# A change to a kernel

A Trainium2 kernel in raw Bass. Each change is traced through the code before it is run; then its result is given, and at the end why.

## The inputs

From the reference program:

~~~python
kernel_name = 'mk_decoder_preln_d1_seqx_r4_7512d7'
~~~

The reference program's inputs, by name, type and shape:

~~~text
x: float32 [1, 2048, 256]
ctx_1024: float32 [1, 1601, 256]
L0_attn_W1_q: float32 [64, 512]
L0_attn_W2_q: float32 [64, 512]
L0_attn_W1_k: float32 [64, 256]
L0_attn_W2_k: float32 [64, 256]
L0_attn_Wv: float32 [256, 256]
L0_attn_bv: float32 [256]
L0_attn_Wo: float32 [256, 256]
L0_attn_bo: float32 [256]
L0_xattn_Wq: float32 [256, 256]
L0_xattn_Wk: float32 [256, 256]
L0_xattn_Wv: float32 [256, 256]
L0_xattn_Wo: float32 [256, 256]
L0_xattn_bo: float32 [256]
L0_ffn_gate_query: float32 [16, 256]
L0_ffn_log_temp: float32 []
L0_ffn_w1: float32 [16, 256, 1024]
L0_ffn_b1: float32 [16, 1024]
L0_ffn_w2: float32 [16, 1024, 256]
L0_ffn_b2: float32 [16, 256]
~~~

## The kernel

This version passes the check below. Parts that the changes do not touch are left out, as marked.

~~~python
from contextlib import ExitStack
import concourse.bass as bass
import numpy as np
from concourse import mybir
F32 = mybir.dt.float32
BF16 = mybir.dt.bfloat16
U32 = mybir.dt.uint32
I32 = mybir.dt.int32
ALU = mybir.AluOpType
ACT = mybir.ActivationFunctionType
AX_X = mybir.AxisListType.X
P = 128
T = 2048
D = 256
DK = D // P
S = 1601
H = 16
DH = D // H
VW = DH + 1
VB = H * VW + (32 - VW)
VP = 288
NC = 6
TB = T // P
TILE = 512
NT = T // TILE
BPT = TILE // P
SB = -(-S // P)
SP = 1604
ST = -(-S // TILE)
E = 16
CAP = 64
FF = 1024
NSLOT = 8
NCH = P // E
CHUNK = T // NCH
NB1 = 5
NONES = 8
NG4 = 4 * NT
KEYS = [(0, 401), (401, 400), (801, 400), (1201, 400)]
EPS = 1e-5
SINK_ITERS = 6
LSCALE = 6.0 ** -0.5
BF16_ONES = float(np.array([0x3F803F80], np.uint32).view(np.float32)[0])
FIRST_PAIRS = [(0, 1), (0, 2), (0, 3)]
OTHER_PAIRS = [(2, 3), (3, 1), (1, 2)]
Q_SLOTS = (0, 1, 0, 1, 2, 0)
K_SLOTS = (0, 0, 1, 1, 0, 2)
NS = len(Q_SLOTS)
W = dict(hungry=0.714, fed=0.0083, act_near=0.2211, max=3.7538, max_ahead=0.0147, max_from=72.59, max_end=8.352,
# ... lines 50 to 52 left out
def build_plan():
    quads, first = [], {}
    for kind in ("self", "cross"):
# ... lines 56 to 63 left out
    def load_x(kind, j):
        use = [(b, len(owner) + b - BPT * j) for b in range(BPT * j, BPT * j + BPT)]
        for b, u in use:
            owner.append((kind, b))
            loads_of[kind, b] = u
        return use
    def prep(j):
        use = load_x("prep", j)
        s = [("x_load", "prep", b, u) for b, u in use] + [("stats", "prep", b, u) for b, u in use] + [("carry", j)]
        for n, (b, u) in enumerate(use):
            s += [("norm", "prep", b, u)]
            if n >= 2:
                s += [("project", use[n - 2][0])]
            s += [("x_turn", "prep", b, u)]
        return s + [("project", use[-2][0]), ("project", use[-1][0])] + [("carry_out", j)] * (j < NT - 1)
# ... lines 79 to 93 left out
    def query(j):
        use = load_x("query", j)
        s = [("x_load", "query", b, u) for b, u in use] + [("stats", "query", b, u) for b, u in use]
        for b, u in use:
            s += [("norm", "query", b, u), ("x_turn", "query", b, u)]
        return s + [("x_query", j, m) for m in range(DK)]
# ... lines 100 to 132 left out
    LAG, LAND, SWITCH = 0.15, 2.3, 0.11
# ... lines 134 to 136 left out
    split_no = {s: n for n, s in enumerate(in_order)}
    def self_share(n):
        kind, j, g, i, _ = quads[n]
        return 1.0 - max(0, i - BPT * j) / BPT if kind == "self" else 1.0
    def work(step, by):
        kind = step[0]
# ... lines 143 to 208 left out
        if kind in ("carry", "carry_out"):
# ... lines 210 to 212 left out
            if kind == "carry_out":
                before = [("x_turn", loads_of["prep", BPT * step[1] + BPT - 1])]
            return [("DVE", 0.12, before, step, LAG)]
        if kind == "project":
            b = step[1]
            return [("PE", 2.3, [("x_turn", loads_of["prep", b]), ("carry", b // BPT)] + bank, ("proj_pe", b), LAG),
                    (by, 0.92, [("proj_pe", b), ("lines", b // BPT - 1, 0)], ("proj", b), LAG)]
        if kind == "lines":
            _, j, part = step
            before = [("proj", b) for b in range(BPT * j, BPT * j + BPT)] if part == 0 else []
            if part == 1:
                return [("DVE", 3.4, [], ("lines_n2", j), LAG), ("POOL", 2.0, [("lines_n2", j)], step, LAG)]
            if part == 2:
                before = [("line_turn_pe", BPT * j - 1), ("lines", j, 1)] + [("slots", 0), ("slots_q",)] * (j == 1)
            return [("DVE", (3.7, 0.0, 5.0)[part], before, step, LAG)]
        if kind == "slots":
            return [("ACT", 2.4, [("lines", 0, 2)], ("slots_q",), LAG), ("DVE", 1.9, [("lines", 0, 2)], step, LAG)]
        if kind == "slot_turn":
            _, b, side = step
            return [("PE", 0.6, [("slots", 0), ("slots_q",)] + bank, ("slot_pe", b, side), LAG),
                    (by, 1.08, [("slot_pe", b, side)], ("slot_in", b, side), LAG)]
        if kind == "line_turn":
            b = step[1]
            return [("PE", 0.5, [("lines", b // BPT, 2)] + bank, ("line_turn_pe", b), LAG),
                    (by, 0.8 if by == "ACT" else 0.57, [("line_turn_pe", b), ("line_stored", b - 4)], ("line_turn", b), LAG),
                    ("SP", 0.6, [("line_turn", b)], ("line_asked", b), 0.0),
                    ("DMA", 1.0, [("line_asked", b)], ("line_stored", b), LAND)]
# ... lines 240 to 246 left out
        if kind in ("ctx_k", "x_query"):
# ... lines 248 to 269 left out
                before += [("ctx_v_pe", SB - 1)]
            if step[1] == 3:
                before += [("line_stored", b) for b in range(TB - BPT, TB)]
            return [("SP", 2.8, before, ("keys_asked", step[1]), 0.0),
                    ("DMA", 10.0, [("keys_asked", step[1])], ("keys", step[1]), LAND)]
        if kind == "ones":
            before = [("parts_stored", split_no["ctx_k", ST - 1, m]) for m in range(DK)] if step[1] >= 3 else []
            return [("POOL", 1.9, before, step, LAG)]
        if kind == "o_turn":
            _, what, b, u = step
            n = first[what, b // BPT, 3] + (BPT * (b // BPT + 1) if what == "self" else SB) - 1
            return [("PE", 0.45, [("evac", n)] + bank, ("turned", what, b), LAG),
                    ("DVE", 0.75, [("turned", what, b)], ("o_turn", u), LAG)]
# ... lines 283 to 296 left out
        if kind in ("qm_load", "qx_load"):
# ... lines 298 to 323 left out
    G_STEPS = ("ctx_k", "ctx_v", "x_turn", "project", "line_turn", "o_turn", "a_turn", "out_proj", "x_query", "max",
               "shift_turn", "gate", "bias_row", "slot_turn")
    EITHER = ("ctx_k", "x_query", "ctx_v", "x_turn", "project", "line_turn", "a_turn", "gate", "slot_turn")
# ... lines 327 to 336 left out
    for u in range(4 * 12):
        at["xn_stored", u] = 0.0
    def place(step, free, by="DVE"):
        here, then, new = dict(free), [], {}
        shape = "columns" if step[0] in ("pv", "max") else "whole"
        if step[0] == "scores":
            shape = "rows" if quads[step[1]][0] == "self" else "columns"
        for engine, us, before, event, lag in work(step, by):
# ... lines 345 to 364 left out
    def weight(name, step):
        if name in ("scores", "pv"):
            return W["hungry"] if free["ACT"] - free["PE"] < W["act_near"] else W["fed"]
        if name == "max":
            want = (done["pv"] - W["max_from"]) / (n_quads - W["max_end"] - W["max_from"])
            return W["max"] if done["max"] < want * len(max_steps) else W["max_ahead"]
        early = ("lines_in", 1, 1) not in at
        if early and name in ("ctx", "lines", "x"):
            return W["early_" + name]
        if name == "x":
            return W["prep"] if ("lines_in", NT - 1, 1) not in at else W["x"]
        return W[name]
# ... lines 377 to 395 left out
        for name, step, got, by, extra in choices:
# ... lines 397 to 408 left out
        _, name, step, (here, then, new), by = best
        free.update(here)
        at.update(new)
        if step[0] in G_STEPS:
# ... lines 413 to 433 left out
def decoder_layer(nc, x, ctx_t, w_self, w_o, w_xq, w_xk, w_xv, w_xo, bv, bo, xbo, gate_t, log_temp, w1, b1, w2, b2, out):
    PLAN, QUADS, G_USE, BY = build_plan()
    n_plan = len(PLAN)
    where = {s: n for n, s in enumerate(PLAN)}
    line_d = nc.dram_tensor("line_d", (2, 3, H * NC, T), BF16, kind="Internal").ap()
    xk_d = nc.dram_tensor("xk_d", (3, D, SP), BF16, kind="Internal").ap()
    xq_d = nc.dram_tensor("xq_d", (3, D, T), BF16, kind="Internal").ap()
    shift_d = nc.dram_tensor("shift_d", (NG4, 3, 4, TILE), BF16, kind="Internal").ap()
    x1_d = nc.dram_tensor("x1_d", (T, D), F32, kind="Internal").ap()
    xn_d = nc.dram_tensor("xn_d", (T, D), F32, kind="Internal").ap()
    affin_d = nc.dram_tensor("affin_d", (T, E), F32, kind="Internal").ap()
    ctx = ExitStack()
    with ctx:
        def sb(name, shape, dt=F32):
            return ctx.enter_context(nc.sbuf_tensor(name, shape, dt))
        def sem(name):
            return ctx.enter_context(nc.semaphore(name))
# ... lines 451 to 470 left out
        lines = even_region[:, 1024:1792].rearrange("p (s h c) -> p s h c", s=8, h=H)
        lines_t = even_region[:, 1792:2560].rearrange("p (s h c) -> p s h c", s=8, h=H)
        line_parts = even_region[:, 2560:3712].bitcast(BF16).rearrange("p (s q n) -> p s q n", s=8, q=3)
        line_n2 = even_region[:, 3712:3840]
        line_rn = even_region[:, 3840:3968]
# ... lines 476 to 508 left out
        xbo_sb = sb("xbo_sb", [P, D])
        ident = sb("ident", [P, P])
        identb = sb("identb", [P, P], BF16)
        half = sb("half", [P, 1])
# ... lines 513 to 570 left out
        ps = [ctx.enter_context(nc.psum_tensor(f"scores{r}", [P, 2, TILE], F32)) for r in range(2)]
        po = ctx.enter_context(nc.psum_tensor("po", [P, TILE], F32))
        pg = [ctx.enter_context(nc.psum_tensor(f"g{r}", [P, TILE], F32)) for r in range(3)]
# ... lines 574 to 577 left out
        g_full = sem("g_full")
        g_free = sem("g_free")
        g_free_act = sem("g_free_act")
        carried = sem("carried")
        raw_read = sem("raw_read")
        bias_col = sem("bias_col")
        lines_n2 = sem("lines_n2")
        lines_rn = sem("lines_rn")
        slots_q = sem("slots_q")
        slots_k = sem("slots_k")
        cast = sem("cast")
        dve_step = sem("dve_step")
        scores_full = sem("scores_full")
        exp_done = sem("exp_done")
# ... lines 592 to 605 left out
        parts_stored = [sem(f"parts_stored{r}") for r in range(2)]
# ... lines 607 to 635 left out
        def g_at(step):
            return G_USE[step]
# ... lines 638 to 642 left out
        G_STEP = list(G_USE)
        def wait_freed(eng, *steps):
            for sm in (g_free, g_free_act):
                counts = [FREED[st][1] for st in steps if FREED[st][0] is sm]
                if counts:
                    eng.wait_ge(sm, max(counts))
        loads = {}
        for st in PLAN:
            if st[0] == "x_load":
                loads[st[3]] = st
        def count_before(test, step):
            return sum(1 for s in PLAN[:where[step]] if test(s))
# ... lines 655 to 666 left out
        for n, (kind, j, g, i, end) in enumerate(QUADS):
# ... lines 668 to 671 left out
        def quad_cols(n):
            kind, j, g, i, _ = QUADS[n]
            off = max(0, i - BPT * j) * P if kind == "self" else 0
            rows = min(P, S - i * P) if kind == "cross" else P
            return off, rows
# ... lines 677 to 679 left out
        NG = len(G_USE)
# ... lines 681 to 689 left out
        TG = {s: NG + n for n, s in enumerate(tail)}
        TF = {s: n_freed["DVE"] + n + 1 for n, s in enumerate(tail)}
        def tail_full(dve, name):
            dve.wait_ge(g_full, TG[name] + 1)
            return pg[TG[name] % 3]
        def tail_bank(pe, name):
            if TG[name] - 3 < NG:
                wait_freed(pe, G_STEP[TG[name] - 3])
            else:
                pe.wait_ge(g_free, TF[name] - 3)
            return pg[TG[name] % 3]
        def load_w1(eng, e):
            s = e % NSLOT
            eng.dma_start(slots[s][:, 0:2048].rearrange("p (k n) -> p k n", k=2),
                          w1[e].rearrange("(k p) n -> p k n", p=P)).then_inc(w1_loaded[s], 16)
        def load_w2(eng, e):
            s = e % NSLOT
            eng.dma_start(slots[s][:, 2048:4096].rearrange("p (k n) -> p k n", k=8),
                          w2[e].rearrange("(k p) n -> p k n", p=P)).then_inc(w2_loaded[s], 16)
        def load_line_side(eng, j, side):
            cols = slice(j * TILE, (j + 1) * TILE)
            slots_of, dst = ((Q_SLOTS, q_line[j % 2]), (K_SLOTS, k_line[:, :, cols]))[side]
            for s, part in enumerate(slots_of):
                src = line_d[side, part, :, cols].rearrange("(a e c) t -> c e a t", e=2, c=NC)
                for e in range(2):
                    eng.dma_start(dst[64 * e + s * NC:64 * e + (s + 1) * NC, :, :],
                                  src[:, e, :, :]).then_inc(lines_loaded[j], 16)
        def copy_to_slots(copy, side):
            for s, part in enumerate((Q_SLOTS, K_SLOTS)[side]):
                src = line_parts.rearrange("p (b s) q (a e c) -> p b s q a e c", s=2, e=2, c=NC)
                dst = slotted.rearrange("p s (b a) c -> p s b a c", b=BPT)
                for e in range(2):
                    c = 64 * e + s * NC
                    last = copy(dst[:, side, :, :, c:c + NC], src[:, :, side, part, :, e, :])
            return last
        block = ctx.enter_context(nc.Block())
        @block.sync
        def _(sp):
# ... lines 728 to 746 left out
            for step in PLAN:
# ... lines 748 to 760 left out
                elif kind in ("ctx_k", "x_query"):
# ... lines 762 to 769 left out
                    else:
                        _, j, m = step
                        dst = xq_d[:, m * P:(m + 1) * P, j * TILE:(j + 1) * TILE]
                        src = parts_q[r]
                    sp.dma_start(dst.rearrange("q p n -> p q n"), src).then_inc(parts_stored[r], 16)
                    n_parts[r] += 1
                elif kind == "keys_load":
                    gi = step[1]
                    for r in range(2):
                        sp.wait_ge(parts_stored[r], 16 * ctx_parts[r])
                    if gi:
                        sp.wait_ge(g_full, max(ctx_users) + 1)
                    if gi == 3:
                        for r in range(4):
# ... lines 784 to 789 left out
                elif kind in ("qm_load", "qx_load"):
                    k = step[1]
                    r = k % 2
                    stored_parts = splits.index(("x_query", k // 4, k % 4 // 2))
                    sp.wait_ge(parts_stored[stored_parts % 2], 16 * (stored_parts // 2 + 1))
                    if k < 2:
                        sp.wait_ge(g_full, g_at(("line_turn", TB - 1)) + 1)
                    elif kind == "qm_load":
                        sp.wait_ge(g_full, g_at(("max", k - 2, BPT - 1, 3, ST - 1)) + 1)
                    else:
                        sp.wait_ge(scores_full, 2 * last_in["cross", (k - 2) // 4, (k - 2) % 4] + 2)
# ... lines 801 to 847 left out
            for r in range(2):
                sp.wait_ge(xn_stored[r], 16 * xn_store_count[r])
            sp.wait_ge(pv_done, len(QUADS))
            for e in range(3, NSLOT):
                load_w1(sp, e)
                load_w2(sp, e)
            def load_b1(i):
                for e in range(2):
                    rows = slice(CAP * e, CAP * (e + 1))
                    sp.dma_start(b1_sb[i % NB1][rows, :], b1[2 * i + e].partition_broadcast(CAP)
                                 ).then_inc(b1_loaded[i % NB1], 16)
# ... lines 859 to 862 left out
            for r in range(2):
                sp.wait_ge(parts_stored[r], 16 * n_parts[r])
            by_parity = b2.rearrange("(i e) d -> e i d", e=2)
            for place, first, last in b2_places:
# ... lines 867 to 872 left out
            def next_w1(i):
                sp.wait_ge(g_free, TF["h", i, 1])
                if i + NB1 < E // 2:
                    load_b1(i + NB1)
                for e in range(2 * i + NSLOT, 2 * i + 2 + NSLOT):
                    load_w1(sp, e)
# ... lines 879 to 888 left out
        def _(pool):
            pool.memset(half[:, :], -0.5).then_inc(const_ready, 1)
            pool.memset(ident[:, :], 0.0).then_inc(const_ready, 1)
            pool.memset(identb[:, :], 0.0).then_inc(const_ready, 1)
            pool.wait_ge(const_ready, 3)
# ... lines 894 to 897 left out
            for step in PLAN:
                kind = step[0]
                if kind == "stats" or (kind == "out_proj" and step[1] == "cross"):
                    u = step[3]
                    pool.wait_ge(var_ready, stat_no[u] + 1)
                    pool.tensor_tensor(rstd[:, u % 4:u % 4 + 1], mv[:, u % 4, 1:2], half[:, 0:1],
                                       ALU.pow).then_inc(rstd_ready, 1)
                elif kind == "bias":
                    u = step[3]
                    if u == biased[0][3]:
                        pool.wait_ge(s_w["rest"], 96)
                        wait_freed(pool, ("bias_row",))
                    pool.wait_ge(x_loaded[u % 4], 16 * (u // 4 + 1))
                    pool.tensor_tensor(xb[:, u % 4, :], xb[:, u % 4, :], (bo_sb if step[1] == "self" else xbo_sb)[:, :],
                                       ALU.add).then_inc(x_biased, 1)
                elif kind == "lines" and step[2] == 1:
                    pool.wait_ge(lines_n2, step[1] + 1)
                    pool.tensor_tensor(line_rn, line_n2, half[:, 0:1].broadcast_to((P, P)), ALU.pow).then_inc(lines_rn, 1)
                elif kind == "ones":
                    if step[1] == 3:
                        pool.wait_ge(g_full, max(ctx_users) + 1)
                        for r in range(2):
                            pool.wait_ge(parts_stored[r], 16 * ctx_parts[r])
                    here = PLAN[:where[step]]
                    if any(t[0] == "stats" for t in here):
                        pool.wait_ge(rstd_ready, sum(1 for t in here if t[0] == "stats" or t[:2] == ("out_proj", "cross")))
                    if any(t[0] == "lines" and t[2] == 1 for t in here):
                        pool.wait_ge(lines_rn, sum(1 for t in here if t[0] == "lines" and t[2] == 1))
                    if any(t[0] == "bias" for t in here):
                        pool.wait_ge(x_biased, sum(1 for t in here if t[0] == "bias"))
                    if any(t[0] == "scores" and t[1] in mask_no for t in here):
                        pool.wait_ge(mask_done, sum(1 for t in here if t[0] == "scores" and t[1] in mask_no))
                    n = H * SP // 2 // NONES
                    pool.memset(cross_region[NS * DH:P, step[1] * n:(step[1] + 1) * n], BF16_ONES).then_inc(k_ones, 1)
# ... lines 932 to 940 left out
            pool.memset(ones[:, :], 1.0).then_inc(const_ready, 1)
            pool.memset(chunk_steps[:, 0:NCH - 1], float(CHUNK)).then_inc(const_ready, 1)
            pool.memset(chunk_steps[:, NCH - 1:NCH], 0.0).then_inc(const_ready, 1)
            pool.wait_ge(const_ready, 8)
# ... lines 945 to 947 left out
            pool.iota(row_no, pattern=[[1, P]], base=0, channel_multiplier=0,
                      allow_small_or_imprecise_dtypes=True).then_inc(const_ready, 1)
            pool.memset(first_half, 1.0).then_inc(const_ready, 1)
            pool.wait_ge(const_ready, 11)
# ... lines 952 to 969 left out
            def gather_x(i):
                pool.indirect_dma_start(
                    x_e[i], None, xn_d, bass.IndirectOffsetOnAxis(idx_gather[:, i:i + 1], 0)).then_inc(gathered[i], 16)
            gather_x(0)
            gather_x(1)
# ... lines 975 to 981 left out
            for i in range(E // 2):
# ... lines 983 to 985 left out
                pool.indirect_dma_start(
                    out, bass.IndirectOffsetOnAxis(idx_scatter[:, i:i + 1], 0), y_e[i], None,
                    compute_op=ALU.add).then_inc(scattered, 16)
            pool.wait_ge(scattered, 16 * (E // 2))
        @block.scalar
        def _(act):
            def full(step):
                act.wait_ge(g_full, g_at(step) + 1)
                return pg[g_at(step) % 3]
# ... lines 995 to 1038 left out
            for step in PLAN:
                if step[0] in ("ctx_k", "x_query"):
                    if BY[step] == "ACT":
# ... lines 1042 to 1046 left out
                        if n >= 2:
                            act.wait_ge(parts_stored[n % 2], 16 * (n // 2))
                        if step[0] == "x_query" and step[1] == 0:
                            act.wait_ge(g_full, g_at(("project", TB - 1)) + 1)
# ... lines 1051 to 1055 left out
                elif step == ("slots", 0):
                    act.wait_ge(lines_split, 1)
                    last = copy_to_slots(act.copy, 0)
                    last.then_inc(slots_q, 1)
                elif step[0] == "scores":
                    _, n, e = step
# ... lines 1062 to 1066 left out
                    act.activation(probs[0:rows, s % 4, :, off:], ps[s % 2][0:rows, :, off:], ACT.Exp,
                                   scale=LSCALE if QUADS[n][0] == "self" else 1.0).then_inc(exp_done, 1)
                elif step[0] == "o_evac":
                    _, which, j, gi, n = step
                    act.wait_ge(pv_done, n + 1)
                    e = evac_no[which, j, gi]
                    if e >= 4:
                        users = [g_at(s) for s in PLAN if s[0] == "o_turn" and s[1] == evacs[e - 4][1]
                                 and s[2] // BPT == evacs[e - 4][2]]
                        act.wait_ge(g_full, max(users) + 1)
                    act.copy(o_sb[:, gi, :], po[:, :]).then_inc(o_free, 1)
                elif step[0] == "weights":
# ... lines 1079 to 1088 left out
            def gelu(i):
                act.wait_ge(h_turned, i + 1)
                if i >= 2:
                    act.wait_ge(g_full, TG["y", i - 2] + 1)
                act.activation(h_t[i % 2], ps[i % 2][:, :, :].rearrange("p a b -> p (a b)"),
                               ACT.Gelu_apprx_tanh).then_inc(gelu_done, 1)
            def y_out(i):
                act.wait_ge(merged, i + 1)
                act.copy(y_e[i], po[:, 0:D]).then_inc(y_ready, 1)
# ... lines 1098 to 1105 left out
        def _(dve):
            steps = [0]
            def link(ins):
                steps[0] += 1
                ins.then_inc(dve_step, 1)
                dve.wait_ge(dve_step, steps[0])
            def full(step):
                dve.wait_ge(g_full, g_at(step) + 1)
                return pg[g_at(step) % 3]
            def block_stats(u):
                r = u % 4
                if u >= 4 and loads[u - 4][1] != "self":
                    dve.wait_ge(xn_ready, norm_no[u - 4] + 1)
                link(dve.bn_stats(bn[:, r, :], xb[:, r, :]))
                link(dve.bn_aggr(mv[:, r, :], bn[:, r, :]))
                dve.tensor_scalar(mv[:, r, 1:2], mv[:, r, 1:2], EPS, None, ALU.add).then_inc(var_ready, 1)
            def split(step, src, parts, n):
                by_act = BY[step] == "ACT"
# ... lines 1124 to 1136 left out
            def parts_free(step):
                n = splits.index(step)
                if n >= 2:
                    dve.wait_ge(parts_stored[n % 2], 16 * (n // 2))
                    dve.wait_ge(parts_ready, n)
                return n % 2
# ... lines 1143 to 1148 left out
            dve.wait_ge(s_w["bv"], 16 * DK)
            dve.tensor_copy(attn_t[:, :, :], bv_col.unsqueeze(2).broadcast_to((P, DK, P))).then_inc(bias_col, 1)
            for step in PLAN:
                kind = step[0]
# ... lines 1153 to 1158 left out
                elif kind == "norm":
# ... lines 1160 to 1169 left out
                    dve.tensor_scalar(xn[:, r, :], xb[:, u % 4, :], mv[:, u % 4, 0:1], rstd[:, u % 4:u % 4 + 1],
                                      ALU.subtract, ALU.mult).then_inc(xn_ready, 1)
                elif kind == "carry":
                    if step[1] == 0:
# ... lines 1174 to 1195 left out
                elif kind == "lines":
# ... lines 1197 to 1219 left out
                        last.then_inc(raw_read, 1)
                        dve.wait_ge(raw_read, j + 1)
                    elif part == 1:
                        link(dve.tensor_tensor(flat, flat, flat_t, ALU.subtract))
                        link(dve.tensor_tensor(flat_t, flat, flat, ALU.mult))
                        link(dve.reduce_sum(line_n2, lines_t.rearrange("p s h c -> p (s h) c"), AX_X))
                        dve.tensor_scalar(line_n2, line_n2, 1e-24, None, ALU.max).then_inc(lines_n2, 1)
                    else:
                        dve.wait_ge(lines_rn, j + 1)
                        if j == 1:
                            dve.wait_ge(slots_q, 1)
                            dve.wait_ge(slots_k, 1)
                        if j >= 2:
                            dve.wait_ge(g_full, g_at(("line_turn", BPT * j - 1)) + 1)
                        link(dve.tensor_tensor(l3, l3, line_rn.unsqueeze(2).broadcast_to((P, 8 * H, NC)), ALU.mult))
# ... lines 1235 to 1247 left out
                elif kind == "bias_row":
                    g = full(step)
                    dve.wait_ge(s_w["rest"], 96)
                    dve.tensor_tensor(bo_sb[:, :], g[:, 0:D], bo_sb[:, :], ALU.add).then_inc(g_free, 1)
                elif kind == "line_turn":
                    b = step[1]
# ... lines 1254 to 1273 left out
                elif kind == "o_turn":
# ... lines 1275 to 1277 left out
                    dve.tensor_tensor(attn[:, :].rearrange("p (h d) -> p h d", h=H), gv[:, :, 0:DH],
                                      rsum[:, :].unsqueeze(2).broadcast_to((P, H, DH)), ALU.mult).then_inc(g_free, 1)
                elif kind == "a_turn":
                    g = full(step)
                    dve.tensor_copy(attn_t[:, :, :], g[:, 0:DK * P].rearrange("p (k n) -> p k n", k=DK)
                                    ).then_inc(g_free, 1)
                elif kind == "out_proj":
                    _, which, b, u = step
                    g = full(step)
                    dve.wait_ge(x_biased, bias_no[u] + 1)
                    dve.tensor_tensor(xb[:, u % 4, :], g[:, 0:D], xb[:, u % 4, :], ALU.add).then_inc(g_free, 1)
                    if which == "cross":
                        wait_freed(dve, step)
# ... lines 1291 to 1302 left out
                elif kind == "shift":
                    k = step[1]
                    if k:
                        dve.wait_ge(g_full, g_at(("shift_turn", k - 1)) + 1)
                    wait_freed(dve, ("max", k, BPT - 1, 3, ST - 1))
                    f0, f1 = shift_f[:, 0, :, :], shift_f[:, 1, :, :]
                    link(dve.reduce_max(f0, mx[:, k % 2, :, :, :], AX_X))
# ... lines 1310 to 1325 left out
            def col_view(ap):
                return ap.rearrange("p b e -> p e b")
            def over_experts(v):
                return v.unsqueeze(2).broadcast_to((P, TB, E))
            def over_blocks(v):
                return v.unsqueeze(1).broadcast_to((P, TB, E))
# ... lines 1332 to 1343 left out
            dve.tensor_copy(same_expert.rearrange("p (c e) -> p c e", e=E),
                            col.unsqueeze(1).broadcast_to((P, NCH, E))).then_inc(same_ready, 1)
            dve.wait_ge(sink_act, 2)
            link(dve.tensor_tensor(sink[:, :, :], sink[:, :, :], over_experts(tmp16[:, 3, :]), ALU.subtract))
# ... lines 1348 to 1350 left out
            dve.wait_ge(g_free, TF["col_turn"])
            dve.tensor_scalar(turned[:, 0, :], ones[0:E, :], turned[:, 1, 0:1], None, ALU.mult).then_inc(router_pe, 1)
            g = tail_full(dve, "col_back")
            dve.tensor_tensor(sink[:, :, :], sink[:, :, :], over_blocks(g[:, 0:E]), ALU.subtract).then_inc(g_free, 1)
            dve.wait_ge(sink_act, 3)
            for it in range(SINK_ITERS):
# ... lines 1357 to 1362 left out
                dve.reciprocal(col, g[:, 0:E]).then_inc(g_free, 1)
                dve.wait_ge(g_free, TF["col_sum", it])
                last = dve.tensor_tensor(affin[:, :, :], affin[:, :, :], over_blocks(col), ALU.mult)
                if it < SINK_ITERS - 1:
# ... lines 1367 to 1377 left out
            for r in range(CAP // 8):
# ... lines 1379 to 1381 left out
                if r < CAP // 8 - 1:
                    link(dve.match_replace(out=chunk_v, in_to_replace=best_v[:, eight], in_values=chunk_v,
                                           imm_value=-1.0))
            dve.tensor_scalar(best_f, best_i, chunk_base, None, ALU.add).then_inc(router_pe, 1)
            g = tail_full(dve, "best_t")
            dve.tensor_copy(best_t, g[0:CAP, 0:P]).then_inc(g_free, 1)
# ... lines 1388 to 1442 left out
            def mark(i):
                if i >= 2:
                    dve.wait_ge(pair_sums, i - 1)
                link(dve.tensor_scalar(marks[i % 2][:, 0:P], ident[:, :], idx_f[:, i:i + 1], None, ALU.mult))
                dve.tensor_scalar(marks[i % 2][:, P:2 * P], row_no, idx_f[:, i:i + 1], None,
                                  ALU.is_equal).then_inc(marked, 1)
            def read_sums(q):
                four = slice(4 * q, 4 * q + 4)
                dve.wait_ge(pair_sums, 4 * q + 4)
                sums = ps[q][:, :, :].rearrange("p a b -> p (a b)").rearrange("p (i n) -> p i n", i=4)
                link(dve.tensor_tensor(mix[:, four, 0:CAP], sums[:, :, 0:CAP],
                                       idx_f[:, four].unsqueeze(2).broadcast_to((P, 4, CAP)), ALU.is_equal))
                dve.scalar_tensor_tensor(out=unused[:, four, :], in0=sums[:, :, P:2 * P], scalar=0.0,
                                         in1=row_no.unsqueeze(1).broadcast_to((P, 4, P)), op0=ALU.is_equal,
                                         op1=ALU.mult).then_inc(sums_read, 1)
            def place_rows():
                dve.wait_ge(sums_read, 2)
                link(dve.reduce_sum(again, mix[:, :, 0:CAP], AX_X))
                link(dve.reduce_max(spare, unused, AX_X))
                link(dve.tensor_scalar(again, again, first_half, None, ALU.subtract))
                link(dve.tensor_scalar(keep, again, -1.0, 1.0, ALU.mult, ALU.add))
                link(dve.tensor_tensor(mix[:, :, CAP:P], ident[:, CAP:P].unsqueeze(1).broadcast_to((P, E // 2, CAP)),
                                       keep.unsqueeze(2).broadcast_to((P, E // 2, CAP)), ALU.mult))
                link(dve.tensor_tensor(spare, spare, idx_f, ALU.subtract))
                link(dve.tensor_tensor(spare, spare, again, ALU.mult))
                dve.tensor_tensor(idx_scatter[:, :], idx_f, spare, ALU.add).then_inc(placed, 1)
            def expert_in(i):
                g = tail_full(dve, ("xe", i))
                dve.tensor_copy(x_et[i % 2], g[:, 0:DK * P].rearrange("p (k n) -> p k n", k=DK)).then_inc(g_free, 1)
            def hidden(i):
                dve.wait_ge(b1_loaded[i % NB1], 32 * (i // NB1 + 1))
                if i >= 2:
                    dve.wait_ge(h_turned, i - 1)
                for f in range(2):
                    g = tail_full(dve, ("h", i, f))
                    dve.tensor_tensor(h_sb[i % 2][:, f * TILE:(f + 1) * TILE], g[:, :],
                                      b1_sb[i % NB1][:, f * TILE:(f + 1) * TILE], ALU.add).then_inc(g_free, 1)
            def expert_out(i):
                dve.wait_ge(gates_gathered[i], 16)
# ... lines 1482 to 1489 left out
                if i >= 2:
                    dve.wait_ge(merged, i - 1)
                dve.tensor_tensor(y_sum[i % 2], g[:, 0:D], b2_sb[i], ALU.add).then_inc(g_free, 1)
            for i in range(4):
                mark(i)
# ... lines 1495 to 1513 left out
        def _(pe):
            def bank(step):
                n = g_at(step)
                if n >= 3:
                    wait_freed(pe, G_STEP[n - 3])
                return pg[n % 3]
# ... lines 1520 to 1565 left out
                    h = 4 * g + a
                    s = 2 * n + a // 2
                    mm = pe.matmul(po[32 * a:32 * a + 32, off:], v[0:rows, i, h * VW:h * VW + 32],
                                   probs[0:rows, s % 4, a % 2, off:], start=(i == 0),
                                   stop=end or (kind == "self" and i >= BPT * j), skip_group_check=off > 0)
                mm.then_inc(pv_done, 1)
            pe.wait_ge(const_ready, 5)
            for step in PLAN:
                kind = step[0]
                if kind == "scores":
                    scores(step[1], step[2])
                elif kind == "pv":
                    values(step[1])
# ... lines 1579 to 1617 left out
                elif kind == "slot_turn":
                    _, b, side = step
                    pe.wait_ge(v_ones, 5)
                    pe.wait_ge(slots_q, 1)
                    pe.wait_ge(slots_k, 1)
                    gb = g[:, :].bitcast(BF16)
# ... lines 1624 to 1677 left out
                    wait_freed(pe, [s for s in PLAN if s[:3] == ("x_turn", "cross", b)][0])
                    c = 1 + (b % BPT) * P
                    for k in range(DK):
                        mm = pe.matmul(g[:, 0:E], xn_t[:, k, c:c + P], gate_sb[:, k, :],
                                       start=(k == 0), stop=(k == DK - 1))
                mm.then_inc(g_full, 1)
            g = tail_bank(pe, "col_turn")
            pe.wait_ge(router_pe, 1)
            pe.transpose(g[0:E, 0:P], tmp16[:, 1, :], ident[:, :]).then_inc(g_full, 1)
            g = tail_bank(pe, "col_back")
            pe.wait_ge(router_pe, 2)
            pe.matmul(g[:, 0:E], turned[:, 0, :], ident[0:E, 0:E], start=True, stop=True).then_inc(g_full, 1)
            pe.wait_ge(const_ready, 6)
            for it in range(SINK_ITERS):
                g = tail_bank(pe, ("col_sum", it))
                pe.wait_ge(router_pe, 3 + it)
                pe.matmul(g[:, 0:E], ones[:, :], tmp16[:, 1, :], start=True, stop=True).then_inc(g_full, 1)
            g = tail_bank(pe, "aff")
            pe.wait_ge(router_pe, 4 + SINK_ITERS)
            pe.transpose(g[:, 0:P], affin_r[:, 0:P], ident[:, :])
            pe.transpose(g[:, P:2 * P], affin_r[:, P:2 * P], ident[:, :]).then_inc(g_full, 1)
            g = tail_bank(pe, "best_t")
            pe.wait_ge(router_pe, 5 + SINK_ITERS)
            pe.transpose(g[0:CAP, 0:P], best_v, ident[:, :]).then_inc(g_full, 1)
            g = tail_bank(pe, "cand_a")
            for c in range(0, NCH, 2):
                mm = pe.matmul(g[0:E, c // 2 * CAP:(c // 2 + 1) * CAP], ident[:, c * E:(c + 1) * E], best_v,
                               start=True, stop=True)
            mm.then_inc(g_full, 1)
            g = tail_bank(pe, "cand_b")
            pe.wait_ge(const_ready, 14)
            pe.wait_ge(g_free, TF["best_t"])
            for c in range(1, NCH, 2):
                mm = pe.matmul(g[0:E, c // 2 * CAP:(c // 2 + 1) * CAP], best_t[:, c * E:(c + 1) * E], mirror,
                               start=True, stop=True)
            mm.then_inc(g_full, 1)
            g = tail_bank(pe, "limit")
            pe.wait_ge(same_ready, 1)
            pe.wait_ge(router_pe, 6 + SINK_ITERS)
            pe.matmul(g[:, 0:8], same_expert[0:E, :], tops[:, CAP - 8:CAP], start=True, stop=True).then_inc(g_full, 1)
            g = tail_bank(pe, "sums")
            pe.wait_ge(const_ready, 16)
            pe.wait_ge(router_pe, 7 + SINK_ITERS)
            pe.matmul(g[:, 0:2], same_expert, counts, start=True, stop=True)
            pe.matmul(g[:, 2:4], chunks_before, counts, start=True, stop=True).then_inc(g_full, 1)
            g = tail_bank(pe, "tops")
            pe.wait_ge(router_pe, 8 + SINK_ITERS)
            pe.matmul(g[0:CAP, 0:E], shifted[0][:, CAP:2 * CAP], same_expert[:, 0:E], start=True, stop=True).then_inc(g_full, 1)
            def expert_in(i):
                g = tail_bank(pe, ("xe", i))
                pe.wait_ge(gathered[i], 16)
                for k in range(DK):
                    mm = pe.transpose(g[:, k * P:(k + 1) * P], x_e[i][:, k * P:(k + 1) * P], ident[:, :])
                mm.then_inc(g_full, 1)
# ... lines 1732 to 1744 left out
            def turn_hidden(i):
                pe.wait_ge(g_free, TF["h", i, 1])
                if i >= 2:
                    pe.wait_ge(gelu_done, i - 1)
                else:
                    pe.wait_ge(sums_read, i + 1)
                pt = ps[i % 2][:, :, :].rearrange("p a b -> p (a b)")
                for f in range(8):
                    mm = pe.transpose(pt[:, f * P:(f + 1) * P], h_sb[i % 2][:, f * P:(f + 1) * P], ident[:, :])
                mm.then_inc(h_turned, 1)
            def expert_out(i):
                g = tail_bank(pe, ("y", i))
                pe.wait_ge(gelu_done, i + 1)
                for n in range(2 * i, 2 * i + 2):
                    pe.wait_ge(w2_loaded[n % NSLOT], 16 * (n // NSLOT + 1))
                for f in range(8):
                    for e in range(2):
                        w = slots[(2 * i + e) % NSLOT][:, 2048:4096].rearrange("p (k n) -> p k n", k=8)
                        mm = pe.matmul(g[CAP * e:CAP * (e + 1), 0:D],
                                       h_t[i % 2][:, f * P + CAP * e:f * P + CAP * (e + 1)], w[:, f, :],
                                       start=(f == 0), stop=(f == 7))
                mm.then_inc(g_full, 1)
            def pair_sum(i):
                pe.wait_ge(marked, i + 1)
                pe.matmul(ps[i // 4][:, i % 4 // 2, i % 2 * 2 * P:(i % 2 + 1) * 2 * P], ones[:, :], marks[i % 2],
                          start=True, stop=True).then_inc(pair_sums, 1)
            def merge(i):
                pe.wait_ge(mixed, i + 1)
                pe.wait_ge(g_free, TF["y", i])
                if i == 0:
                    pe.wait_ge(placed, 1)
                    pe.wait_ge(o_free, len(evacs))
                else:
                    pe.wait_ge(y_ready, i)
                pe.matmul(po[:, 0:D], mix[:, i, :], y_sum[i % 2], start=True, stop=True).then_inc(merged, 1)
            pe.wait_ge(exp_done, 2 * len(QUADS))
            for i in range(4):
                pair_sum(i)
            expert_in(0)
            expert_in(1)
            hidden(0)
            pair_sum(4)
# ... lines 1787 to 1803 left out
def kernel(**inputs):
# ... lines 1805 to 1807 left out
    def turned(name):
        return np.ascontiguousarray(np.asarray(inputs[name]).T)
    def array(name):
        return np.ascontiguousarray(np.asarray(inputs[name]))
# ... lines 1812 to 1833 left out
    args = [nc.dram_tensor(f"in_{n}", a.shape, mybir.dt.from_np(a.dtype), kind="ExternalInput").ap()
            for n, a in layout.items()]
    out = nc.dram_tensor("out", (T, D), F32, kind="ExternalOutput").ap()
# ... lines 1837 to 1840 left out
~~~

## The check

Each version is built for the chip and then run in the instruction-level simulator with its race detector on. The run must end, and the outputs must be finite and agree with the reference within bounds. A version can fail by a data race, a semaphore race, a deadlock, NaN or inf, wrong values, a read of memory that it has not written, or a refusal by the build. The simulator fills memory that was never written with NaN and refuses most reads of bytes that still belong to an earlier tile.

## Change 1, to the kernel above

~~~diff
--- before.py
+++ after.py
@@ -216,21 +216,19 @@
         if kind == "project":
             b = step[1]
             return [("PE", 2.3, [("x_turn", loads_of["prep", b]), ("carry", b // BPT)] + bank, ("proj_pe", b), LAG),
-                    (by, 0.92, [("proj_pe", b), ("lines", b // BPT - 1, 0)], ("proj", b), LAG)]
+                    (by, 0.8 if by == "ACT" else 0.92, [("proj_pe", b), ("lines", b // BPT - 1, 0)], ("proj", b), LAG)]
         if kind == "lines":
             _, j, part = step
             before = [("proj", b) for b in range(BPT * j, BPT * j + BPT)] if part == 0 else []
-            if part == 1:
-                return [("DVE", 3.4, [], ("lines_n2", j), LAG), ("POOL", 2.0, [("lines_n2", j)], step, LAG)]
             if part == 2:
                 before = [("line_turn_pe", BPT * j - 1), ("lines", j, 1)] + [("slots", 0), ("slots_q",)] * (j == 1)
-            return [("DVE", (3.7, 0.0, 5.0)[part], before, step, LAG)]
+            return [("DVE", (3.7, 6.8, 5.0)[part], before, step, LAG)]
         if kind == "slots":
-            return [("ACT", 2.4, [("lines", 0, 2)], ("slots_q",), LAG), ("DVE", 1.9, [("lines", 0, 2)], step, LAG)]
+            return [("ACT", 4.3, [("lines", 0, 2)], ("slots_q",), LAG), ("DVE", 2.7, [("lines", 0, 2)], step, LAG)]
         if kind == "slot_turn":
             _, b, side = step
             return [("PE", 0.6, [("slots", 0), ("slots_q",)] + bank, ("slot_pe", b, side), LAG),
-                    (by, 1.08, [("slot_pe", b, side)], ("slot_in", b, side), LAG)]
+                    (by, 1.05 if by == "ACT" else 0.75, [("slot_pe", b, side)], ("slot_in", b, side), LAG)]
         if kind == "line_turn":
             b = step[1]
             return [("PE", 0.5, [("lines", b // BPT, 2)] + bank, ("line_turn_pe", b), LAG),
@@ -273,7 +271,9 @@
             return [("SP", 2.8, before, ("keys_asked", step[1]), 0.0),
                     ("DMA", 10.0, [("keys_asked", step[1])], ("keys", step[1]), LAND)]
         if kind == "ones":
-            before = [("parts_stored", split_no["ctx_k", ST - 1, m]) for m in range(DK)] if step[1] >= 3 else []
+            before = []
+            if step[1] >= 3:
+                before = [("parts_stored", split_no["ctx_k", ST - 1, m]) for m in range(DK)] + [("ctx_v_pe", SB - 1)]
             return [("POOL", 1.9, before, step, LAG)]
         if kind == "o_turn":
             _, what, b, u = step
@@ -581,8 +581,6 @@
         carried = sem("carried")
         raw_read = sem("raw_read")
         bias_col = sem("bias_col")
-        lines_n2 = sem("lines_n2")
-        lines_rn = sem("lines_rn")
         slots_q = sem("slots_q")
         slots_k = sem("slots_k")
         cast = sem("cast")
@@ -910,9 +908,6 @@
                     pool.wait_ge(x_loaded[u % 4], 16 * (u // 4 + 1))
                     pool.tensor_tensor(xb[:, u % 4, :], xb[:, u % 4, :], (bo_sb if step[1] == "self" else xbo_sb)[:, :],
                                        ALU.add).then_inc(x_biased, 1)
-                elif kind == "lines" and step[2] == 1:
-                    pool.wait_ge(lines_n2, step[1] + 1)
-                    pool.tensor_tensor(line_rn, line_n2, half[:, 0:1].broadcast_to((P, P)), ALU.pow).then_inc(lines_rn, 1)
                 elif kind == "ones":
                     if step[1] == 3:
                         pool.wait_ge(g_full, max(ctx_users) + 1)
@@ -921,8 +916,6 @@
                     here = PLAN[:where[step]]
                     if any(t[0] == "stats" for t in here):
                         pool.wait_ge(rstd_ready, sum(1 for t in here if t[0] == "stats" or t[:2] == ("out_proj", "cross")))
-                    if any(t[0] == "lines" and t[2] == 1 for t in here):
-                        pool.wait_ge(lines_rn, sum(1 for t in here if t[0] == "lines" and t[2] == 1))
                     if any(t[0] == "bias" for t in here):
                         pool.wait_ge(x_biased, sum(1 for t in here if t[0] == "bias"))
                     if any(t[0] == "scores" and t[1] in mask_no for t in here):
@@ -1112,6 +1105,14 @@
             def full(step):
                 dve.wait_ge(g_full, g_at(step) + 1)
                 return pg[g_at(step) % 3]
+            def rsqrt(y, v, t):
+                yi, vi = y.bitcast(I32), v.bitcast(I32)
+                link(dve.tensor_scalar(yi, vi, 1, None, ALU.logical_shift_right))
+                link(dve.tensor_scalar(yi, yi, -1.0, float(0x5F3759DF), ALU.mult, ALU.add))
+                for _ in range(3):
+                    link(dve.tensor_tensor(t, y, y, ALU.mult))
+                    link(dve.scalar_tensor_tensor(out=t, in0=t, scalar=-0.5, in1=v, op0=ALU.mult, op1=ALU.mult))
+                    link(dve.scalar_tensor_tensor(out=y, in0=t, scalar=1.5, in1=y, op0=ALU.add, op1=ALU.mult))
             def block_stats(u):
                 r = u % 4
                 if u >= 4 and loads[u - 4][1] != "self":
@@ -1223,9 +1224,9 @@
                         link(dve.tensor_tensor(flat, flat, flat_t, ALU.subtract))
                         link(dve.tensor_tensor(flat_t, flat, flat, ALU.mult))
                         link(dve.reduce_sum(line_n2, lines_t.rearrange("p s h c -> p (s h) c"), AX_X))
-                        dve.tensor_scalar(line_n2, line_n2, 1e-24, None, ALU.max).then_inc(lines_n2, 1)
+                        link(dve.tensor_scalar(line_n2, line_n2, 1e-24, None, ALU.max))
+                        rsqrt(line_rn, line_n2, flat_t[:, 0:P])
                     else:
-                        dve.wait_ge(lines_rn, j + 1)
                         if j == 1:
                             dve.wait_ge(slots_q, 1)
                             dve.wait_ge(slots_k, 1)
@@ -1569,6 +1570,9 @@
                                    probs[0:rows, s % 4, a % 2, off:], start=(i == 0),
                                    stop=end or (kind == "self" and i >= BPT * j), skip_group_check=off > 0)
                 mm.then_inc(pv_done, 1)
+            def keep_busy(n):
+                for _ in range(n):
+                    pe.matmul(ps[0][:, 0, 0:D], ident[:, :], xbo_sb[:, :], start=True, stop=True)
             pe.wait_ge(const_ready, 5)
             for step in PLAN:
                 kind = step[0]
@@ -1681,21 +1685,28 @@
                         mm = pe.matmul(g[:, 0:E], xn_t[:, k, c:c + P], gate_sb[:, k, :],
                                        start=(k == 0), stop=(k == DK - 1))
                 mm.then_inc(g_full, 1)
+                if kind == "out_proj" and where[step] > where["pv", len(QUADS) - 1]:
+                    keep_busy(3)
+            keep_busy(6)
             g = tail_bank(pe, "col_turn")
             pe.wait_ge(router_pe, 1)
             pe.transpose(g[0:E, 0:P], tmp16[:, 1, :], ident[:, :]).then_inc(g_full, 1)
+            keep_busy(1)
             g = tail_bank(pe, "col_back")
             pe.wait_ge(router_pe, 2)
             pe.matmul(g[:, 0:E], turned[:, 0, :], ident[0:E, 0:E], start=True, stop=True).then_inc(g_full, 1)
             pe.wait_ge(const_ready, 6)
             for it in range(SINK_ITERS):
+                keep_busy(5 if it else 3)
                 g = tail_bank(pe, ("col_sum", it))
                 pe.wait_ge(router_pe, 3 + it)
                 pe.matmul(g[:, 0:E], ones[:, :], tmp16[:, 1, :], start=True, stop=True).then_inc(g_full, 1)
+            keep_busy(2)
             g = tail_bank(pe, "aff")
             pe.wait_ge(router_pe, 4 + SINK_ITERS)
             pe.transpose(g[:, 0:P], affin_r[:, 0:P], ident[:, :])
             pe.transpose(g[:, P:2 * P], affin_r[:, P:2 * P], ident[:, :]).then_inc(g_full, 1)
+            keep_busy(25)
             g = tail_bank(pe, "best_t")
             pe.wait_ge(router_pe, 5 + SINK_ITERS)
             pe.transpose(g[0:CAP, 0:P], best_v, ident[:, :]).then_inc(g_full, 1)
@@ -1711,15 +1722,18 @@
                 mm = pe.matmul(g[0:E, c // 2 * CAP:(c // 2 + 1) * CAP], best_t[:, c * E:(c + 1) * E], mirror,
                                start=True, stop=True)
             mm.then_inc(g_full, 1)
+            keep_busy(15)
             g = tail_bank(pe, "limit")
             pe.wait_ge(same_ready, 1)
             pe.wait_ge(router_pe, 6 + SINK_ITERS)
             pe.matmul(g[:, 0:8], same_expert[0:E, :], tops[:, CAP - 8:CAP], start=True, stop=True).then_inc(g_full, 1)
+            keep_busy(2)
             g = tail_bank(pe, "sums")
             pe.wait_ge(const_ready, 16)
             pe.wait_ge(router_pe, 7 + SINK_ITERS)
             pe.matmul(g[:, 0:2], same_expert, counts, start=True, stop=True)
             pe.matmul(g[:, 2:4], chunks_before, counts, start=True, stop=True).then_inc(g_full, 1)
+            keep_busy(12)
             g = tail_bank(pe, "tops")
             pe.wait_ge(router_pe, 8 + SINK_ITERS)
             pe.matmul(g[0:CAP, 0:E], shifted[0][:, CAP:2 * CAP], same_expert[:, 0:E], start=True, stop=True).then_inc(g_full, 1)
@@ -1777,6 +1791,7 @@
                 else:
                     pe.wait_ge(y_ready, i)
                 pe.matmul(po[:, 0:D], mix[:, i, :], y_sum[i % 2], start=True, stop=True).then_inc(merged, 1)
+            keep_busy(2)
             pe.wait_ge(exp_done, 2 * len(QUADS))
             for i in range(4):
                 pair_sum(i)
~~~

### Trace

1. Hunks in the diff's order.
 - Planner costs: `project`, `slots`, `slot_turn` and `lines` get new times. The `lines` part 1 entry loses its POOL half and becomes one DVE entry of 6.8.
 - Planner `ones`: for `step[1] >= 3` the event `("ctx_v_pe", SB - 1)` joins `before`.
 - Semaphores `lines_n2` and `lines_rn` are removed.
 - Pool: the `lines` branch (writer of `line_rn`) goes, and so does the wait on `lines_rn` in `ones`.
 - DVE: a new `rsqrt(y, v, t)`; part 1 calls it with `line_rn`, `line_n2`, `flat_t[:, 0:P]`; part 2 drops its wait.
 - PE: a new `keep_busy(n)` writes `ps[0][:, 0, 0:D]` from `ident` and `xbo_sb`; it is called after late `out_proj` steps, between router steps, and before `pair_sum(0)`.

2. Planner. Each engine walks `PLAN` in one order, so changed times can change that order. Can this make a wait refer to a later step? `keys_load` for `gi > 0` waits `g_full, max(ctx_users) + 1`, and its planner entry already uses `("ctx_v_pe", SB - 1)`, so the event name exists. Pool's `ones` step 3 carries the same `g_full` wait, which the old planner did not model. The new entry puts the step after those PE steps in the plan, so the order moves toward the runtime wait. The body of `place` that tests `before` is left out. The build could stall if a stream placed `ones` in front of `ctx_v` on the same list; those stream lists are not printed, and nothing printed shows that.

3. Removed semaphores. Printed uses of `lines_n2`: its declaration, Pool's wait, and DVE's `.then_inc(lines_n2, 1)`. Of `lines_rn`: its declaration, Pool's increment, the wait in `ones`, and DVE's wait `j + 1`. The diff removes every one, so no wait is left without its increment. The Pool loop now meets `("lines", j, 1)` and matches no branch, which is harmless.

4. Does `ones` lose an ordering it needed? `pool.memset(cross_region[NS * DH:P, ...])` writes partitions 96 to 127, `n = 16*1604/2/8 = 1604` columns a step. The removed wait was on Pool's own earlier `line_rn` writes, in `even_region`, which that memset does not write. Steps 3 to 7 keep the `ctx_users` and `parts_stored` waits. Steps 0 to 2 have no `ctx_users` or `parts_stored` wait in either version, and the count of `lines` steps ahead of them came from the plan. With the Pool `lines` instruction gone, there is nothing left for that wait to count.

5. Did DVE need `lines_rn` for anything besides `line_rn`? It also implied that earlier Pool work was done. Pool's outputs to DVE have their own semaphores: DVE waits `x_biased, bias_no[u] + 1` in `out_proj`, and `rstd_ready` is Pool's increment for the `rstd` that `norm` reads (that wait lies in left-out lines). The write-after-read on `line_n2` for the next `j` is now DVE against DVE.

6. `rsqrt` ordering. Consecutive DVE instructions are not safe read-after-write without a semaphore; the Trainium skill's VectorE page says the drain does not cover it. Each instruction goes through `link`, which increments `dve_step` and waits for the running count. The clamp `link(dve.tensor_scalar(line_n2, ...ALU.max))` is now linked too. The last instruction, writing `line_rn`, is linked, so part 2's `line_rn.unsqueeze(2)` sees finished data. The number of links is the same Python counter, so added ones keep the count exact: two plus nine per call.

7. Bytes and shapes. `line_n2` is columns 3712:3840 and `line_rn` 3840:3968, each 128 floats; `8 * H = 128` matches. `t` is `flat_t[:, 0:P]`, 128 floats in the squares' buffer of 768 columns. Are the squares still wanted? Their only reader in part 1 is `reduce_sum(line_n2, lines_t...)`, linked before the clamp. Part 2 starts from `l3` and `line_rn`, and its next printed line does not read the squares. The rest of part 2 is left out, but the old contents there were squares of the lines, which no further step of a normalisation needs. First reads: `yi` is written by the shift before being read, `t` by `y*y` before use. No unwritten read occurs.

8. Arithmetic for real values. Take `v = 1.0`, bits 0x3F800000. The shift gives 0x1FC00000. Logical shifts act on raw bits, and `v` is positive through the clamp at 1e-24. Next, `-x + 0x5F3759DF` goes through fp32 for int32 operands, exact only below 2^24, as the skill states. At 1.6e9 the spacing is 128, so the seed moves by some tens of units in 2^23, a relative change near 1e-5. The seed is about 0.966. Newton: `t = y*y`, then `(t * -0.5) * v`, then `(t + 1.5) * y`. Three rounds take a 3.4% error to about 2e-3, 5e-6 and rounding level. At `v = 1e-24`, `y` is 1e12 and `y*y` is 1e24, finite. The keyword form of `scalar_tensor_tensor` is the one `read_sums` uses. Operands are SBUF and start on the same partition, so no quadrant mismatch arises.

9. `keep_busy` operands. `ident` is [128,128] fp32 and `xbo_sb` [128,256] fp32; output [128,256] fp32 is 1024 bytes, inside one 2 KiB bank of `ps[0]`. A legal matmul with `start=True`. Is `xbo_sb` loaded? Pool waits `s_w["rest"], 96` and then reads it in the cross bias; DVE's `bias_row` also waits 96 before its `g_free` increment. PE waits for that bank release before later users of it, so a late PE read is ordered behind the load. No printed line writes `xbo_sb` afterwards; `bias_row` writes `bo_sb`. `ident` is covered by `pe.wait_ge(const_ready, 5)`.

10. `ps[0]` against ACT. The risk: ACT's exp reads `ps[s % 2]` while PE writes the same bank, which would be a collision. The first call requires `where[step] > where["pv", len(QUADS) - 1]`. That last `pv` reads `probs[..., s % 4, ...]` for `s = 2n` and `2n + 1`, and probs come from the exps. `values`' wait lines are left out, but its reads cannot be ordered without `exp_done` at `2 * len(QUADS)`, and ACT completes in order on that counter. So PE has passed all exps, though the explicit `pe.wait_ge(exp_done, 2 * len(QUADS))` stands after `keep_busy(2)`. The earlier explicit wait is therefore not what protects the first calls; the last `pv` is.

11. `ps[0]` in the tail. Every router step uses `pg`, through `tail_bank`. DVE's `read_sums(0)` reads `ps[0]` only after `pair_sums >= 4`, and `pair_sum(0)` follows the last `keep_busy` in PE order; matmuls start and complete in program order, so the filler lands first. `pair_sum` uses `start=True`, so it overwrites filler data. Gelu reads come after `h_turned`, later still.

12. Counters beside the filler. `keep_busy` carries no increment, so `g_full`, `TG` and `TF` keep their values. It sits after `mm.then_inc(g_full, 1)`, and the filler waits on nothing, so no cycle can form. `mm` is not rebound.

13. Weighing. No printed line shows a fault. The riskiest new access is the write to `ps[0]` after the last `pv`; it closes through the probs that this `pv` reads and through the in-order exps. The residue is the reordered plan, whose builder is partly unseen. The forecast is that the version passes.

Verdict before the run: it passes the check (chance of passing: 82 in 100).

### Result

The version passed the check.

## Why change 1 passed

A near version deadlocked:

~~~text
DeadlockException: Deadlock detected!
simulate(): machine quiescent with 21 timeline(s) still parked — deadlock:
  Core 0: PE waits for PL, PL waits for PE.
  Core 0: PE is stuck at I-8908 (Matmult, kernel.py:1567): mask_done (Sem122) is 46 and must be >= 48. PL I-1083 (TensorScalarAffineSelect, kernel.py:930) would add 1, but comes 5 instructions after I-1077, where PL is stuck; 81 more instructions would add to it.
  Core 0: PL is stuck at I-1077 (EventSemaphore, just before kernel.py:922): g_full (Sem110) is 73 and must be >= 76. PE I-8917 (Matmult, kernel.py:1618) would add 1, but comes 8 instructions after I-8908, where PE is stuck; 1233 more instructions would add to it.
[cut]
~~~

From that version to this one:

~~~diff
--- before.py
+++ after.py
@@ -272,5 +272,7 @@
                     ("DMA", 10.0, [("keys_asked", step[1])], ("keys", step[1]), LAND)]
         if kind == "ones":
-            before = [("parts_stored", split_no["ctx_k", ST - 1, m]) for m in range(DK)] if step[1] >= 3 else []
+            before = []
+            if step[1] >= 3:
+                before = [("parts_stored", split_no["ctx_k", ST - 1, m]) for m in range(DK)] + [("ctx_v_pe", SB - 1)]
             return [("POOL", 1.9, before, step, LAG)]
         if kind == "o_turn":
~~~

The fragile place is Pool's `ones` step 3, which runs `pool.wait_ge(g_full, max(ctx_users) + 1)`. PE and Pool each issue their instructions in `PLAN` order, so the planner must not put that step ahead of mask work that PE needs before it can reach the last context matmul. The old planner entry listed only the `parts_stored` events. The added `("ctx_v_pe", SB - 1)` makes the planner hold the step until PE's last `ctx_v`, which matches the runtime wait.

The near version differs only in those lines, and it deadlocked. Pool stood at a `g_full` wait (73, needing 76) just before line 922, which by the diff's offsets is the `memset` of `ones` in that version, so it is the wait in `ones`. The mask instruction I-1083 came 5 instructions behind it. PE stood at I-8908 with `mask_done` at 46, needing 48, and its next `g_full` increment, I-8917, came 8 instructions later. Each waited for work queued behind the other.

The same unmodelled wait stands in the earlier passing kernel. There the order made from the old costs likely protected it; the new costs, `(3.7, 6.8, 5.0)[part]` with no Pool half among them, likely moved it. The deciding rule, in-order streams with a wait the planner must model, comes from the code and the message.

`keep_busy` carries no increment, and its first writes to `ps[0]` follow the last `pv`.

On a chip. No chip run of this version is shown, and a pass in the simulator leaves that open.

The trace in hindsight. The forecast was right. Step 2 decided it: it saw that the `g_full` wait was one "which the old planner did not model" and that the new event moves the plan toward it. It did not name the opposing half, PE's `mask_done` wait on masks queued behind `ones`.

Step 4 is false in "Steps 3 to 7 keep the `ctx_users` and `parts_stored` waits": the code has `if step[1] == 3:`, so only step 3 issues them, and later steps follow it in Pool's stream.

Step 2 on `place`, step 4 on the region not being overwritten, step 7 on the rest of part 2 and step 10 on `values` rested on left-out lines. The pass settles the plan order and the `rsqrt` accuracy for this check.

To carry over. When a static planner orders in-order engine streams and its costs change, check that every runtime semaphore wait of a step also appears among that step's planner dependencies. A wait that the planner omits may have been safe only by the old order.
